# Readability pass over a cross-attention and mixture-of-experts kernel: a shared helper for the replicated adapter operand, a renamed routing scratch tensor, rewrapped lines

A Trainium2 kernel in raw Bass, reviewed for correctness before it was run.

## The reference

~~~python
import numpy as np
import jax
import jax.numpy as jnp
def _softmax(x, axis=-1):
    return jax.nn.softmax(x, axis=axis)
def _gelu(x):
    return jax.nn.gelu(x, approximate=True)
def _silu(x):
    return jax.nn.silu(x)
def _sigmoid(x):
    return jax.nn.sigmoid(x)
def _layernorm(x, axis=-1, eps=1e-05):
    m = jnp.mean(x, axis=axis, keepdims=True)
    v = jnp.var(x, axis=axis, keepdims=True)
    return (x - m) / jnp.sqrt(v + eps)
def _scatter_add(tgt, idx, src, axis=0):
    return tgt.at[idx].add(src)
def _segment_sum(src, seg, n):
    return jax.ops.segment_sum(src, seg, n)
kernel_name = 'mk_xattn_ffn_d1_seqx_r8_701e8e'
def setup_inputs(seed: int=0):
    np.random.seed(seed)
    _w = jnp.asarray
    def _rec_inputs():
        import jax
        import jax.numpy as jnp
        _rk = jax.random.key(seed)
        x = -0.000125 + 0.9999 * jax.random.normal(jax.random.fold_in(_rk, 1), (4, 256, 256), jnp.float32)
        _lenS = 256 - jax.random.randint(jax.random.fold_in(_rk, 7), (4,), 0, max(1, 256 // 4) + 1, jnp.int32)
        _lenS2 = 256 - jax.random.randint(jax.random.fold_in(_rk, 8), (4,), 0, max(1, 256 // 4) + 1, jnp.int32)
        _ctx_2048P = jax.random.normal(jax.random.fold_in(_rk, 11), (4, 16, 256), jnp.float32)
        _ctx_2048c = jax.random.dirichlet(jax.random.fold_in(_rk, 511), 0.3 * jnp.ones((16,), jnp.float32), (4, 256))
        _ctx_2048t = jnp.einsum('bsk,bkd->bsd', _ctx_2048c, _ctx_2048P)
        _ctx_2048t = _ctx_2048t * jax.lax.rsqrt(jnp.mean(jnp.square(_ctx_2048t)) + 1e-12) * 0.953939
        ctx_2048 = -1.52775e-05 + 0.999936 * (_ctx_2048t + 0.3 * jax.random.normal(jax.random.fold_in(_rk, 611), (4, 256, 256), jnp.float32))
        _validS = jnp.arange(256)[None, :] < _lenS[:, None]
        _validS2 = jnp.arange(256)[None, :] < _lenS2[:, None]
        _causal = jnp.tril(jnp.ones((256, 256), dtype=bool))
        mask_BxS2_ff1 = jnp.where(jnp.ones((4, 256), dtype=bool), 1.0, 0.0).astype(jnp.float32)
        return (x, ctx_2048, mask_BxS2_ff1)
    x, ctx_2048, mask_BxS2_ff1 = _rec_inputs()
    def _L0_xattn_setup():
        import jax, jax.numpy as jnp
        import numpy as np
        H = 256
        NH = 16
        HD = H // NH
        FD = 64
        key = jax.random.key(seed)
        ks = jax.random.split(key, 12)
        B, S = (4, 512)
        s = 1.0 / np.sqrt(H)
        sf = 1.0 / np.sqrt(HD)
        return {'query': jax.random.normal(ks[0], (B, S, H), jnp.float32), 'key': jax.random.normal(ks[1], (B, S, H), jnp.float32), 'value': jax.random.normal(ks[2], (B, S, H), jnp.float32), 'attention_mask': jnp.ones((B, S), jnp.float32), 'Wq': jax.random.normal(ks[3], (H, H), jnp.float32) * s, 'bq': jnp.zeros((H,), jnp.float32), 'Wk': jax.random.normal(ks[4], (H, H), jnp.float32) * s, 'bk': jnp.zeros((H,), jnp.float32), 'Wv': jax.random.normal(ks[5], (H, H), jnp.float32) * s, 'bv': jnp.zeros((H,), jnp.float32), 'Wqf': jax.random.normal(ks[6], (FD, HD), jnp.float32) * sf, 'Wkf': jax.random.normal(ks[7], (FD, HD), jnp.float32) * sf, 'Wo': jax.random.normal(ks[8], (H, H), jnp.float32) * s, 'bo': jnp.zeros((H,), jnp.float32)}
    _L0_xattn_all = _L0_xattn_setup()
    _L0_xattn_in = {k: v for k, v in _L0_xattn_all.items() if k in ('Wq', 'bq', 'Wk', 'bk', 'Wv', 'bv', 'Wqf', 'Wkf', 'Wo', 'bo')}
    del _L0_xattn_all
    def _L0_ffn_setup():
        import jax, jax.numpy as jnp
        import numpy as np
        from jax import lax
        DIM = 256
        E = 8
        K = 2
        RANK = 32
        CAP_FACTOR = 1.25
        def gelu(x):
            return jax.nn.gelu(x, approximate=False)
        def _moe_forward(x, gate_w, w1, b1, w2, b2, wd, wu, sw1, sb1, sw2, sb2, swd, swu):
            B, S, D = x.shape
            T = B * S
            cap = max(1, int(T * CAP_FACTOR / E))
            xt = x.reshape(T, D)
            logits = xt @ gate_w
            probs_full = jax.nn.softmax(logits, axis=-1)
            top_p, top_i = lax.top_k(probs_full, K)
            out = jnp.zeros_like(xt)
            for k in range(K):
                e = top_i[:, k]
                w = top_p[:, k]
                onehot = jax.nn.one_hot(e, E, dtype=jnp.int32)
                pos_all = jnp.cumsum(onehot, axis=0) - 1
                pos = jnp.take_along_axis(pos_all, e[:, None], axis=1)[:, 0]
                keep = pos < cap
                pos_c = jnp.where(keep, pos, cap)
                buf = jnp.zeros((E, cap, D), x.dtype).at[e, pos_c].set(xt * keep[:, None].astype(x.dtype), mode='drop')
                h = gelu(jnp.einsum('ecd,edf->ecf', buf, w1) + b1[:, None, :])
                y = jnp.einsum('ecf,efd->ecd', h, w2) + b2[:, None, :]
                a = jnp.einsum('ecr,erd->ecd', gelu(jnp.einsum('ecd,edr->ecr', buf, wd)), wu)
                y = y + a
                tok = y[e, jnp.minimum(pos_c, cap - 1)]
                out = out + tok * keep[:, None].astype(x.dtype) * w[:, None]
            sh = gelu(xt @ sw1 + sb1) @ sw2 + sb2
            sh = sh + gelu(xt @ swd) @ swu
            out = out + 0.2 * sh
            return out.reshape(B, S, D)
        key = jax.random.key(seed)
        ks = jax.random.split(key, 16)
        s = 0.02
        d, h = (DIM, 4 * DIM)
        inp = {'x': jax.random.normal(ks[0], (4, 256, d), dtype=jnp.float32), 'gate_w': jax.random.normal(ks[1], (d, E), dtype=jnp.float32) * s, 'w1': jax.random.normal(ks[2], (E, d, h), dtype=jnp.float32) * s, 'b1': jnp.zeros((E, h), dtype=jnp.float32), 'w2': jax.random.normal(ks[3], (E, h, d), dtype=jnp.float32) * s, 'b2': jnp.zeros((E, d), dtype=jnp.float32), 'wd': jax.random.normal(ks[4], (E, d, RANK), dtype=jnp.float32) * s, 'wu': jax.random.normal(ks[5], (E, RANK, d), dtype=jnp.float32) * s, 'sw1': jax.random.normal(ks[6], (d, h), dtype=jnp.float32) * s, 'sb1': jnp.zeros((h,), dtype=jnp.float32), 'sw2': jax.random.normal(ks[7], (h, d), dtype=jnp.float32) * s, 'sb2': jnp.zeros((d,), dtype=jnp.float32), 'swd': jax.random.normal(ks[8], (d, RANK), dtype=jnp.float32) * s, 'swu': jax.random.normal(ks[9], (RANK, d), dtype=jnp.float32) * s}
        return inp
    _L0_ffn_all = _L0_ffn_setup()
    _L0_ffn_in = {k: v for k, v in _L0_ffn_all.items() if k in ('gate_w', 'w1', 'b1', 'w2', 'b2', 'wd', 'wu', 'sw1', 'sb1', 'sw2', 'sb2', 'swd', 'swu')}
    del _L0_ffn_all
    return {'x': x, 'ctx_2048': ctx_2048, 'mask_BxS2_ff1': mask_BxS2_ff1, 'L0_xattn_Wq': _L0_xattn_in['Wq'], 'L0_xattn_bq': _L0_xattn_in['bq'], 'L0_xattn_Wk': _L0_xattn_in['Wk'], 'L0_xattn_bk': _L0_xattn_in['bk'], 'L0_xattn_Wv': _L0_xattn_in['Wv'], 'L0_xattn_bv': _L0_xattn_in['bv'], 'L0_xattn_Wqf': _L0_xattn_in['Wqf'], 'L0_xattn_Wkf': _L0_xattn_in['Wkf'], 'L0_xattn_Wo': _L0_xattn_in['Wo'], 'L0_xattn_bo': _L0_xattn_in['bo'], 'L0_ffn_gate_w': _L0_ffn_in['gate_w'], 'L0_ffn_w1': _L0_ffn_in['w1'], 'L0_ffn_b1': _L0_ffn_in['b1'], 'L0_ffn_w2': _L0_ffn_in['w2'], 'L0_ffn_b2': _L0_ffn_in['b2'], 'L0_ffn_wd': _L0_ffn_in['wd'], 'L0_ffn_wu': _L0_ffn_in['wu'], 'L0_ffn_sw1': _L0_ffn_in['sw1'], 'L0_ffn_sb1': _L0_ffn_in['sb1'], 'L0_ffn_sw2': _L0_ffn_in['sw2'], 'L0_ffn_sb2': _L0_ffn_in['sb2'], 'L0_ffn_swd': _L0_ffn_in['swd'], 'L0_ffn_swu': _L0_ffn_in['swu']}
def reference(x, ctx_2048, mask_BxS2_ff1, L0_xattn_Wq, L0_xattn_bq, L0_xattn_Wk, L0_xattn_bk, L0_xattn_Wv, L0_xattn_bv, L0_xattn_Wqf, L0_xattn_Wkf, L0_xattn_Wo, L0_xattn_bo, L0_ffn_gate_w, L0_ffn_w1, L0_ffn_b1, L0_ffn_w2, L0_ffn_b2, L0_ffn_wd, L0_ffn_wu, L0_ffn_sw1, L0_ffn_sb1, L0_ffn_sw2, L0_ffn_sb2, L0_ffn_swd, L0_ffn_swu):
    import jax
    import jax.numpy as jnp
    def _L0_xattn_ref(query, key, value, attention_mask, Wq, bq, Wk, bk, Wv, bv, Wqf, Wkf, Wo, bo):
        import jax, jax.numpy as jnp
        import numpy as np
        H = 256
        NH = 16
        HD = H // NH
        FD = 64
        B, Sq, _ = query.shape
        Sk = key.shape[1]
        def heads(x, W, b, S):
            return (x @ W.T + b).reshape(B, S, NH, HD).transpose(0, 2, 1, 3)
        q = heads(query, Wq, bq, Sq)
        k = heads(key, Wk, bk, Sk)
        v = heads(value, Wv, bv, Sk)
        q_prime = jax.nn.relu(jnp.einsum('bhnd,fd->bhnf', q, Wqf))
        k_prime = jax.nn.relu(jnp.einsum('bhnd,fd->bhnf', k, Wkf))
        k_prime = k_prime * attention_mask[:, None, :, None]
        kv = jnp.einsum('bhnf,bhne->bhfe', k_prime, v)
        qkv = jnp.einsum('bhmf,bhfe->bhme', q_prime, kv)
        k_sum = jnp.sum(k_prime, axis=2)
        qk_sum = jnp.einsum('bhmf,bhf->bhm', q_prime, k_sum)[..., None]
        out = qkv / (qk_sum + 1e-08)
        out = out.transpose(0, 2, 1, 3).reshape(B, Sq, H)
        return out @ Wo.T + bo
    def _L0_ffn_ref(x, gate_w, w1, b1, w2, b2, wd, wu, sw1, sb1, sw2, sb2, swd, swu):
        import jax, jax.numpy as jnp
        import numpy as np
        from jax import lax
        DIM = 256
        E = 8
        K = 2
        RANK = 32
        CAP_FACTOR = 1.25
        def gelu(x):
            return jax.nn.gelu(x, approximate=False)
        def _moe_forward(x, gate_w, w1, b1, w2, b2, wd, wu, sw1, sb1, sw2, sb2, swd, swu):
            B, S, D = x.shape
            T = B * S
            cap = max(1, int(T * CAP_FACTOR / E))
            xt = x.reshape(T, D)
            logits = xt @ gate_w
            probs_full = jax.nn.softmax(logits, axis=-1)
            top_p, top_i = lax.top_k(probs_full, K)
            out = jnp.zeros_like(xt)
            for k in range(K):
                e = top_i[:, k]
                w = top_p[:, k]
                onehot = jax.nn.one_hot(e, E, dtype=jnp.int32)
                pos_all = jnp.cumsum(onehot, axis=0) - 1
                pos = jnp.take_along_axis(pos_all, e[:, None], axis=1)[:, 0]
                keep = pos < cap
                pos_c = jnp.where(keep, pos, cap)
                buf = jnp.zeros((E, cap, D), x.dtype).at[e, pos_c].set(xt * keep[:, None].astype(x.dtype), mode='drop')
                h = gelu(jnp.einsum('ecd,edf->ecf', buf, w1) + b1[:, None, :])
                y = jnp.einsum('ecf,efd->ecd', h, w2) + b2[:, None, :]
                a = jnp.einsum('ecr,erd->ecd', gelu(jnp.einsum('ecd,edr->ecr', buf, wd)), wu)
                y = y + a
                tok = y[e, jnp.minimum(pos_c, cap - 1)]
                out = out + tok * keep[:, None].astype(x.dtype) * w[:, None]
            sh = gelu(xt @ sw1 + sb1) @ sw2 + sb2
            sh = sh + gelu(xt @ swd) @ swu
            out = out + 0.2 * sh
            return out.reshape(B, S, D)
        return _moe_forward(x, gate_w, w1, b1, w2, b2, wd, wu, sw1, sb1, sw2, sb2, swd, swu)
    x = x + _L0_xattn_ref(_layernorm(x, axis=-1), ctx_2048, ctx_2048, mask_BxS2_ff1, L0_xattn_Wq, L0_xattn_bq, L0_xattn_Wk, L0_xattn_bk, L0_xattn_Wv, L0_xattn_bv, L0_xattn_Wqf, L0_xattn_Wkf, L0_xattn_Wo, L0_xattn_bo)
    x = x + _L0_ffn_ref(_layernorm(x, axis=-1), L0_ffn_gate_w, L0_ffn_w1, L0_ffn_b1, L0_ffn_w2, L0_ffn_b2, L0_ffn_wd, L0_ffn_wu, L0_ffn_sw1, L0_ffn_sb1, L0_ffn_sw2, L0_ffn_sb2, L0_ffn_swd, L0_ffn_swu)
    return x
_drawn_inputs = setup_inputs
def setup_inputs(seed=0):
    import zlib
    import numpy as np
    out = dict(_drawn_inputs(seed))
    spreads = {'L0_xattn_bq': (0.0, 0.8),
     'L0_xattn_bk': (0.0, 0.8),
     'L0_xattn_bv': (0.0, 0.1),
     'L0_xattn_bo': (0.0, 0.1),
     'L0_ffn_b1': (0.0, 0.8),
     'L0_ffn_b2': (0.0, 0.38),
     'L0_ffn_sb1': (0.0, 0.8),
     'L0_ffn_sb2': (0.0, 0.424)}
    factors = {'L0_ffn_wd': 8.0,
     'L0_ffn_wu': 8.0,
     'L0_ffn_sw1': 2.961,
     'L0_ffn_sw2': 2.724,
     'L0_ffn_swd': 8.0,
     'L0_ffn_swu': 8.0}
    for name, (base, spread) in spreads.items():
        noise = np.random.default_rng([zlib.crc32(name.encode()), seed]).standard_normal(out[name].shape)
        drawn = base * np.exp(spread * noise) if base else spread * noise
        out[name] = jnp.asarray(drawn.astype(out[name].dtype))
    for name, factor in factors.items():
        out[name] = (out[name] * factor).astype(out[name].dtype)
    return out
~~~

## The kernel before

This version passed the check below.

Parts that the change does not touch are left out, as marked.

~~~python
from contextlib import ExitStack
import numpy as np
import concourse.bass as bass
from concourse import mybir
ACT = mybir.ActivationFunctionType
ALU = mybir.AluOpType
AX_X = mybir.AxisListType.X
F32 = mybir.dt.float32
F32R = mybir.dt.float32r
BF16 = mybir.dt.bfloat16
I32 = mybir.dt.int32
P = 128
B, S, D = 4, 256, 256
T = B * S
TT = S // P
NT = T // P
KD = D // P
NH, HD, FD = 16, 16, 64
E = 8
CAP = int(T * 1.25 / E)
SLOTS = 2 * CAP
ST = 4
SP = SLOTS // ST
FH = 1024
MH = FH // P
RANK = 32
LN_EPS = 1e-5
DEN_EPS = 1e-8
GP = 32
META = 2
ROW = D + META
NOWHERE = 1 << 20
CH = 1024
AD = KD * RANK + D
AP3 = 3 * RANK
NB = 10
BQ, BK, MK = NB, NB + 2, NB + 4
BCOLS = MK + NT
C_ID, C_TRI, C_ONE, C_EXP, C_BASE = 0, P, 2 * P, 3 * P, 3 * P + E
CCOLS = C_BASE + 2 * NT
NG = MH + 1
FIRST = 2
TAIL = FIRST + E
ROUNDS = ((0, 4), (4, 6), (6, 8))
def attention_groups():
# ... lines 46 to 68 left out
    bank += [5, 6, 7, 5, 6, 7, 5, 6, 7]
    return order, bank
def build_program(nc, x, ctx, attw, wch, adw, gw, bcol_d, bexp_d, brow_d, cst_d, dest_d, pre_d, xbuf, ybuf, out):
    ORDER, BANK = attention_groups()
    AT = {g: n for n, g in enumerate(ORDER)}
    with ExitStack() as stack:
        def sb(name, shape, dt, on=stack):
            return on.enter_context(nc.sbuf_tensor(name, shape, dt))
        def sem(name):
            return stack.enter_context(nc.semaphore(name))
        ps = [stack.enter_context(nc.psum_tensor(f"bank{i}", [P, 512], F32)) for i in range(8)]
        cst = sb("cst", [P, CCOLS], F32)
        ident = cst[:, C_ID:C_ID + P]
        tri_ones = sb("tri_ones", [P, 2 * P], BF16)
        ones = sb("ones", [P, FD], F32)
        bcol = sb("bcol", [P, BCOLS], F32)
        brow = sb("brow", [P, 3, D], F32)
# ... lines 86 to 89 left out
        res = sb("res", [P, NT, D], F32)
        rows = sb("rows", [P, NT, ROW], F32)
        xt_hi = sb("xt_hi", [P, KD, T], F32R)
        xt_lo = sb("xt_lo", [P, KD, T], F32R)
        raw = [sb(f"raw{q}", [P, CH], F32) for q in range(4)]
        raw_ad = sb("raw_ad", [P, AD], F32)
        sw_hi = [sb(f"sw_hi{q}", [P, CH], F32R) for q in range(4)]
        sw_lo = [sb(f"sw_lo{q}", [P, CH], F32R) for q in range(4)]
        sdn_hi = sb("sdn_hi", [P, KD, 3, RANK], F32R)
        sdn_lo = sb("sdn_lo", [P, KD, 3, RANK], F32R)
        sup = sb("sup", [AP3, D], F32R)
        lgt = sb("lgt", [E, 2 * S], F32)
        lg = sb("lg", [P, NT, E], F32)
        z = sb("z", [P, NT, E], F32)
        hot = sb("hot", [P, NT, 2, E], BF16)
        tmp16 = sb("tmp16", [P, NT, 2, E], F32)
        top = sb("top", [P, NT, E], F32)
        top_i = sb("top_i", [P, NT, E], mybir.dt.uint32)
        expert_no = sb("expert_no", [P, NT, 2], F32)
        place = sb("place", [P, NT, 2], F32)
        slot = sb("slot", [P, NT, 2], F32)
        slot_i = sb("slot_i", [P, NT, 2], I32)
        pre = sb("pre", [P, ROW], F32)
        tmp_exp = sb("tmp_exp", [P, NT, E], F32)
        esum = sb("esum", [P, NT], F32)
        prob = sb("prob", [P, 2, NT], F32)
        stats2 = sb("stats2", [P, TT, 6], F32)
        mv2 = sb("mv2", [P, TT, 2], F32)
        warm = sb("warm", [P, 1], F32)
        minus_half = sb("minus_half", [P, TT], F32)
        sd2 = sb("sd2", [P, TT], F32)
        rstd2 = sb("rstd2", [P, TT], F32)
        nmr2 = sb("nmr2", [P, TT], F32)
        att = ExitStack()
        num = [sb(f"num{j}", [P, S], F32, att) for j in range(2)]
        den = [sb(f"den{j}", [P, S], F32, att) for j in range(2)]
        rden = [sb(f"rden{j}", [P, S], F32, att) for j in range(2)]
# ... lines 127 to 186 left out
        bo_added, sb2_added = sem("bo_added"), sem("sb2_added")
        qkv_copied = sem("qkv_copied")
        inverted, divided, o_high, o_split = sem("inverted"), sem("divided"), sem("o_high"), sem("o_split")
        v_high, v_masked, v_split = sem("v_high"), sem("v_masked"), sem("v_split")
# ... lines 191 to 197 left out
        w_ld = [sem(f"w_ld{q}") for q in range(4)]
        w_hi = [sem(f"w_hi{q}") for q in range(4)]
        w_lo = [sem(f"w_lo{q}") for q in range(4)]
        ad_ld, ad_hi, ad_lo = sem("ad_ld"), sem("ad_hi"), sem("ad_lo")
        bias_ld = [sem(f"bias_ld{i}") for i in range(2)]
        g1_full, gelu_done, h_hi_done, h_split = sem("g1_full"), sem("gelu_done"), sem("h_hi_done"), sem("h_split")
        sh_full, sh_evac = sem("sh_full"), sem("sh_evac")
        y_full, y_evac = sem("y_full"), sem("y_evac")
        xg_ld = [sem(f"xg_ld{i}") for i in range(2)]
        meta_ld = [sem(f"meta_ld{i}") for i in range(2)]
        tin_full, tin_hi, tin_evac = sem("tin_full"), sem("tin_hi"), sem("tin_evac")
        tout_full, tout_evac = sem("tout_full"), sem("tout_evac")
        y_sent = [sem(f"y_sent{i}") for i in range(2)]
        yk_ld = [sem(f"yk_ld{i}") for i in range(2)]
        prob_ready = sem("prob_ready")
        rows_weighted, rows_summed = sem("rows_weighted"), sem("rows_summed")
        combined = sem("combined")
        stored = sem("stored")
        LAST_ATT = AT[("qkv", B - 1, 1)] + 1
        def split3(w_h, w_l, m_h, m_l):
            return ((w_h, m_h), (w_h, m_l), (w_l, m_h))
        def lgt_column(n):
            return S if n == 2 else 0
        def kv_blocks(dst, b, j, i):
            c = HD * (2 * j + i)
            half = slice(FD * i, FD * i + FD)
            kept = lambda ap: ap.rearrange("p g (s x) -> p g s x", s=2)[:, :, :, c:c + HD]
            return (kept(dst[half, j::2, :]),
                    kept(ps[BANK[AT[("tkv", b, j)]]][half, :].rearrange("p (g x) -> p g x", g=4)))
        def raw_aw(i):
            return raw[1 + i // 2][:, (i % 2) * (CH // 2):(i % 2 + 1) * (CH // 2)]
        def xtok(b):
            return x[b].rearrange("(t p) d -> p t d", p=P)
        EVAC = {g: sum(other[0] not in ("kv", "qkv", "lg") for other in ORDER[:n + 1]) for g, n in AT.items()}
        def wait_finished(eng, group):
            if group[0] == "kv":
                eng.wait_ge(kv_copied, 2 * group[1] + group[2] + 1)
            elif group[0] == "lg":
                eng.wait_ge(lg_copied, group[1] + 1)
            elif group[0] == "qkv":
                eng.wait_ge(qkv_copied, 4 * (2 * group[1] + group[2] + 1))
            else:
                eng.wait_ge(att_evac, EVAC[group])
        def wait_bank(eng, bank):
            wait_finished(eng, [ORDER[n] for n in range(LAST_ATT) if BANK[n] == bank][-1])
        block = stack.enter_context(nc.Block())
        @block.sync
        def _(eng):
            def load_raw(u, q):
                eng.dma_start(raw[q][:, :], wch[u, q]).then_inc(w_ld[q], 16)
            def load_adapter(u):
                eng.dma_start(raw_ad[:, :], adw[u]).then_inc(ad_ld, 16)
            def load_rows(e, par):
                eng.dma_start(xg[par][:, :, :],
# ... lines 252 to 284 left out
            eng.dma_start(xbuf.rearrange("(a p) c -> p a c", p=P),
                          pre[:, :].unsqueeze(1).to_broadcast([P, E * SLOTS // P, ROW])).then_inc(prefilled, 16)
            eng.dma_start(ybuf.rearrange("(a p) c -> p a c", p=P),
                          pre[:, 0:D].unsqueeze(1).to_broadcast([P, 2 * NT, D])).then_inc(prefilled, 16)
            def load_expert_weights(e):
                for q in range(4):
                    eng.wait_ge(w_lo[q], e + 1)
                    load_raw(e + 1, q)
                    if q == 1:
                        eng.wait_ge(ad_lo, 2 * e + 2)
                        load_adapter(e + 1)
            load_expert_weights(0)
# ... lines 297 to 323 left out
            for part in range(2):
                for k in range(2):
                    tiles = slice(part * NT // 2, (part + 1) * NT // 2)
                    eng.dma_start(yk[:, k, tiles, :], yview[:, k, tiles]).then_inc(yk_ld[part], 16)
            oview = out.rearrange("b (t p) d -> p (b t) d", p=P)
            for tiles, added, shared in ((slice(0, 4), 2, 4), (slice(4, 6), 4, 6), (slice(6, 7), 5, 7), (slice(7, 8), 6, 8)):
# ... lines 330 to 334 left out
        def _(eng):
# ... lines 336 to 347 left out
            def add_row(b, i, done):
                tok = res[:, TT * b:TT * b + TT, :]
                g.tensor_tensor(tok, tok, brow[:, i, :].unsqueeze(1).to_broadcast([P, TT, D]),
                                ALU.add).then_inc(done, 1)
            def values_low(b):
                eng.wait_ge(v_high, TT * b + TT)
# ... lines 354 to 357 left out
                for tt in range(TT):
                    g.tensor_tensor(v_lo[:, tt, :, 0:FD], v32[:, tt, :].rearrange("p (g c) -> p g c", g=4),
                                    v_hi[:, tt, :, 0:FD], ALU.subtract).then_inc(v_split, 1)
            def low_half(dst, src, hi):
                return g.tensor_tensor(dst[:, :], src[:, :], hi[:, :], ALU.subtract)
# ... lines 363 to 373 left out
            def divide(b):
                for j in range(2):
                    n = 2 * b + j
                    eng.wait_ge(qkv_copied, 4 * n + 4)
                    eng.wait_ge(inverted, n + 1)
                    g.tensor_tensor(o32[:, j, :], num[j][:, :], rden[j][:, :], ALU.mult).then_inc(divided, 1)
                    eng.wait_ge(o_high, n + 1)
                    g.tensor_tensor(o_lo[:, j, :], o32[:, j, :], o_hi[:, j, :], ALU.subtract).then_inc(o_split, 1)
            def add_bo(b):
                eng.wait_ge(ln1_out, TT * b + TT)
# ... lines 384 to 398 left out
            def invert_deviation(b):
                eng.wait_ge(ln2_mv, TT * b + TT)
                g.tensor_scalar(sd2[:, :], mv2[:, :, 1], LN_EPS, None, ALU.add).then_inc(ln2_sd, 1)
                eng.wait_ge(ln2_sd, b + 1)
                g.tensor_tensor(rstd2[:, :], sd2[:, :], minus_half[:, :], ALU.pow).then_inc(ln2_rs, 1)
# ... lines 404 to 455 left out
            for n, t in enumerate(range(NT // 2, NT)):
                eng.wait_ge(rows_weighted, 2 * n + 2)
                g.tensor_tensor(yk[:, 0, t, :], yk[:, 0, t, :], yk[:, 1, t, :], ALU.add).then_inc(rows_summed, 1)
        @block.scalar
        def _(eng):
# ... lines 461 to 467 left out
            def chunk_hi(i):
                eng.wait_ge(aw_ld[i], 16)
                a.activation(aw_hi[i][:, :], raw_aw(i), ACT.Copy).then_inc(aw_hi_done, 1)
            def ln_sqrt(mvt, sdt, s_mv, s_sd, b):
                eng.wait_ge(s_mv, TT * b + TT)
                a.activation(sdt[:, :], mvt[:, :, 1], ACT.Sqrt, bias=LN_EPS).then_inc(s_sd, 1)
            def ln_apply(dst, rs, nm, s_rs, s_out, b):
                eng.wait_ge(s_rs, 2 * b + 2)
                for tt in range(TT):
                    a.activation(dst(tt), res[:, TT * b + tt, :], ACT.Identity,
                                 scale=rs[:, tt:tt + 1], bias=nm[:, tt:tt + 1]).then_inc(s_out, 1)
            def ln1_sqrt(b):
                ln_sqrt(mv[b % 2], sd[b % 2], ln1_mv, ln1_sd, b)
# ... lines 481 to 486 left out
            def turned_hi(stage, dst, b):
                full(stage, b)
                hi_done(a.activation(dst[:, :, :], ps[BANK[AT[(stage, b, 0)]]][:, :], ACT.Copy))
            def biased_hi(stage, dst, c, b):
                full(stage, b)
# ... lines 492 to 495 left out
            def values_hi(b):
                wait_finished(eng, ("v", b, 0))
                for tt in range(TT):
                    a.activation(v_hi[:, tt, :, 0:FD], v32[:, tt, :].rearrange("p (g c) -> p g c", g=4), ACT.Copy,
                                 scale=bcol[:, MK + TT * b + tt:MK + TT * b + tt + 1]).then_inc(v_high, 1)
            def features_hi(stage, dst, b, js):
                for j in js:
                    full(stage, b, j)
                    hi_done(a.activation(dst(j), ps[BANK[AT[(stage, b, j)]]][:, :], ACT.Relu))
            def shared_weights_hi(q):
                eng.wait_ge(w_ld[q], 16)
                a.activation(sw_hi[q][:, :], raw[q][:, :], ACT.Copy).then_inc(w_hi[q], 1)
            def normed_hi(b):
                full("t2", b)
                hi_done(a.activation(xt_hi[:, :, S * b:S * b + S],
                                     ps[BANK[AT[("t2", b, 0)]]][:, :].rearrange("p (k n) -> p k n", k=KD), ACT.Copy))
            ln1_sqrt(0)
            chunk_hi(0)
# ... lines 514 to 519 left out
            eng.wait_ge(bcol_ld, 16)
            a.activation(mask_hi[:, :], bcol[:, MK:MK + NT], ACT.Copy).then_inc(mask_hi_done, 1)
            biased_hi("k", k_hi, BK, 0)
            values_hi(0)
            biased_hi("q", q_hi, BQ, 0)
            chunk_hi(4)
            chunk_hi(5)
            eng.wait_ge(misc_ld, 32)
            a.activation(gate_hi[:, :, :], gate_raw[:, :, :], ACT.Copy).then_inc(gate_hi_done, 1)
            def quotients(b, js):
                for j in js:
                    full("qkv", b, j)
                    bank = ps[BANK[AT[("qkv", b, j)]]]
                    for i in range(2):
                        a.activation(den[j][FD * i:FD * i + FD, :], bank[FD:P, S * i:S * i + S], ACT.Identity,
                                     bias=DEN_EPS).then_inc(qkv_copied, 1)
                    for i in range(2):
                        a.activation(num[j][FD * i:FD * i + FD, :], bank[0:FD, S * i:S * i + S], ACT.Copy).then_inc(qkv_copied, 1)
            def logits_copy(n):
                full("lg", n)
                lo, hi = ROUNDS[n]
                c = lgt_column(n)
                a.activation(lgt[:, c:c + (hi - lo) * P], ps[BANK[AT[("lg", n, 0)]]][0:E, 0:(hi - lo) * P],
                             ACT.Copy).then_inc(lg_copied, 1)
            def quotients_hi(b, j):
                eng.wait_ge(divided, 2 * b + j + 1)
                a.activation(o_hi[:, j, :], o32[:, j, :], ACT.Copy).then_inc(o_high, 1)
            def gelu_groups(body, ms, n, bias):
                for m in ms:
                    g0 = body * NG + m
                    eng.wait_ge(g1_full, g0 + 1)
                    if not isinstance(body, int) or g0 >= 3:
                        eng.wait_ge(h_split, g0 - 2)
# ... lines 553 to 559 left out
            for b in range(B):
# ... lines 561 to 576 left out
                for j in range(2):
                    full("kv", b, j)
                    a.activation(kvm[:, 2 * j:2 * j + 2, :], ps[BANK[AT[("kv", b, j)]]][:, :], ACT.Copy).then_inc(kv_copied, 1)
                if b == 0:
                    ln1_apply(1)
                if b + 2 < B:
                    ln1_sqrt(b + 2)
                for j in range(2):
                    full("tkv", b, j)
                    for i in range(2):
                        dst, src = kv_blocks(kvt_hi, b, j, i)
                        hi_done(a.activation(dst, src, ACT.Copy))
                if last:
                    break
                if b:
                    ln_sqrt(mv2, sd2, ln2_mv, ln2_sd, b - 1)
                turned_hi("tx", nt_hi, b + 1)
                biased_hi("k", k_hi, BK, b + 1)
                if b:
                    ln2_apply(b - 1)
                shared_weights_hi(b)
                values_hi(b + 1)
                biased_hi("q", q_hi, BQ, b + 1)
                if b:
                    normed_hi(b - 1)
                if b == 1:
                    eng.wait_ge(ad_ld, 16)
                    a.activation(sdn_hi[:, :, :, :], raw_ad[:, 0:KD * RANK].rearrange("p (k r) -> p k r", k=KD).unsqueeze(2).to_broadcast([P, KD, 3, RANK]), ACT.Copy).then_inc(ad_hi, 1)
                    a.activation(sup[:, :], raw_ad[0:AP3, KD * RANK:AD], ACT.Copy).then_inc(ad_hi, 1)
                quotients(b, range(2))
            shared_weights_hi(B - 1)
            a.activation(warm[:, :], bcol[:, 0:1], ACT.Gelu)
            quotients(B - 1, [0])
            quotients(B - 1, [1])
            gelu_groups(0, range(2), S, shared_bias)
            ln2_apply(B - 2)
            gelu_groups(0, range(2, 3), S, shared_bias)
            normed_hi(B - 2)
            quotients_hi(B - 1, 0)
            quotients_hi(B - 1, 1)
            logits_copy(1)
            def expert_hi(e, q):
                if isinstance(e, int) and e == 0:
                    eng.wait_ge(att_full, LAST_ATT)
                elif q < 2:
                    eng.wait_ge(g1_full, (e - 1 + FIRST) * NG + 4 * q + 4)
                else:
                    eng.wait_ge(y_full, 2 * e)
                eng.wait_ge(w_ld[q], 16 * e + 32)
                a.activation(ew_hi[q][:, :], raw[q][:, :], ACT.Copy).then_inc(w_hi[q], 1)
            def down_hi(e):
                if not (isinstance(e, int) and e == 0):
                    eng.wait_ge(g1_full, (e - 1 + FIRST) * NG + NG)
                eng.wait_ge(ad_ld, 16 * e + 32)
                a.activation(dn_hi[:, :, :, :], raw_ad[:, 0:KD * RANK].rearrange("p (k r) -> p k r", k=KD).unsqueeze(2).to_broadcast([P, KD, 3, RANK]), ACT.Copy).then_inc(ad_hi, 1)
            def up_hi(e):
                a.activation(up[:, :], raw_ad[0:AP3, KD * RANK:AD], ACT.Copy).then_inc(ad_hi, 1)
            def rows_hi(e, par):
                for k in range(KD):
                    eng.wait_ge(tin_full, 2 * e + 1 + k)
                    a.activation(xe_hi[:, k, :], ps[5 + k][:, 0:SLOTS], ACT.Copy).then_inc(tin_hi, 1)
            gelu_groups(0, range(3, 5), S, shared_bias)
            ln2_apply(B - 1)
            gelu_groups(0, range(5, 6), S, shared_bias)
            normed_hi(B - 1)
            gelu_groups(0, range(6, NG), S, shared_bias)
            logits_copy(2)
            expert_hi(0, 0)
            expert_hi(0, 1)
            gelu_groups(1, range(NG), S, shared_bias)
            down_hi(0)
            eng.wait_ge(z_ready, 2)
            a.activation(tmp_exp[:, :, :], z[:, :, :], ACT.Exp).then_inc(exp_done, 1)
            a.activation(prob[:, 1, :], prob[:, 0, :], ACT.Exp).then_inc(exp_done, 1)
            a.activation(warm[:, :], bcol[:, 0:1], ACT.Gelu)
            rows_hi(0, 0)
# ... lines 653 to 667 left out
                for d in range(KD):
                    eng.wait_ge(y_full, 2 * e + 1 + d)
                    a.activation(ye[:, d, :], ps[3 + d][:, 0:SLOTS], ACT.Identity,
                                 bias=bexp[par][:, MH + d:MH + d + 1]).then_inc(y_evac, 1)
            expert(0, 0, 16)
            with eng.Fori(0, 3) as i:
                expert(2 * i + 1, 1, 16 * i + 16)
                expert(2 * i + 2, 0, 16 * i + 32)
            expert(E - 1, 1, 64, last=True)
            for body in (TAIL, TAIL + 1):
                gelu_groups(body, range(NG), S, shared_bias)
            eng.wait_ge(prob_ready, 1)
            eng.wait_ge(yk_ld[1], 32)
            for t in range(NT // 2, NT):
                for k in range(2):
                    a.activation(yk[:, k, t, :], yk[:, k, t, :], ACT.Copy, scale=prob[:, k, t:t + 1]).then_inc(rows_weighted, 1)
        @block.tensor
        def _(eng):
            pe = nc.tensor
            def mm(dst, pairs, last_inc=None, start=True, stop=True):
                for n, (w, m) in enumerate(pairs):
                    ins = pe.matmul(dst, w, m, start=start and n == 0, stop=stop and n == len(pairs) - 1)
                return ins
            def bank_of(g):
                n = AT[g]
                before = [ORDER[i] for i in range(n) if BANK[i] == BANK[n]]
                if before:
                    wait_finished(eng, before[-1])
                return ps[BANK[n]]
            def done(stage, b, j=0):
                wait_finished(eng, (stage, b, j))
# ... lines 699 to 707 left out
            def aw(i, c, n):
                return aw_hi[i][:, c:c + n], aw_lo[i][:, c:c + n]
            def project(stage, b, i, src_hi, src_lo):
                bank = bank_of((stage, b, 0))
# ... lines 712 to 928 left out
            places(1)
            eng.wait_ge(ad_lo, 2)
            shared_hidden(0, 0, range(8, NG))
            logits(2)
# ... lines 933 to 964 left out
            def expert(e, par, seen, first=False, last=False):
# ... lines 966 to 972 left out
                half(range(4, MH))
                eng.wait_ge(ad_lo, 2 * e + 3)
                half([MH])
                if not first:
# ... lines 977 to 991 left out
                eng.wait_ge(h_split, body * NG + NG)
                eng.wait_ge(ad_lo, 2 * e + 4)
                for d in range(KD):
                    pe.matmul(ps[3 + d][:, 0:SLOTS], up[:, d * P:d * P + P], a_st[:, :],
# ... lines 996 to 1010 left out
        def _(eng):
            v = nc.vector
            steps = [0]
            def own(ins):
                steps[0] += 1
                ins.then_inc(step, 1)
                eng.wait_ge(step, steps[0])
            def full(stage, b, j=0):
                eng.wait_ge(att_full, AT[(stage, b, j)] + 1)
                return ps[BANK[AT[(stage, b, j)]]]
            def evac(ins):
                ins.then_inc(att_evac, 1)
            hi_seen = [0]
            def after_hi(n=1):
                hi_seen[0] += n
                eng.wait_ge(att_hi, hi_seen[0])
            def low(dst, src, hi):
                return v.tensor_tensor(dst, src, hi, ALU.subtract)
            def statistics(b, st, mvt, s_mv):
# ... lines 1030 to 1061 left out
            def chunk_low(i):
                eng.wait_ge(aw_hi_done, i + 1)
                low(aw_lo[i][:, :], raw_aw(i), aw_hi[i][:, :]).then_inc(aw_lo_done, 1)
            eng.wait_ge(x_in[0], 16)
            statistics(0, stats, mv[0], ln1_mv)
# ... lines 1067 to 1073 left out
            eng.wait_ge(mask_hi_done, 1)
            v.tensor_tensor(mask_lo[:, :], bcol[:, MK:MK + NT], mask_hi[:, :], ALU.subtract).then_inc(const_ready, 1)
            biased_low("k", k_lo, k_hi, BK, 0)
            eng.wait_ge(brow_ld, 16)
# ... lines 1078 to 1080 left out
            def attention_sum(b):
                bank = full("wo", b)
                eng.wait_ge(bo_added, b + 1)
                tok = res[:, TT * b:TT * b + TT, :]
                evac(v.tensor_tensor(tok, bank[:, :].rearrange("p (t d) -> p t d", t=TT), tok, ALU.add))
                wait_finished(eng, ("wo", b, 0))
                statistics(b, stats2, mv2, ln2_mv)
            def keys_low(b, j):
                bank = full("kf", b, j)
                after_hi()
                evac(relu_low(kf_lo[:, j // 2, j % 2, :], bank, kf_hi[:, j // 2, j % 2, :]))
            def queries_low(b, j):
                bank = full("qf", b, j)
                after_hi()
                evac(relu_low(qf_lo[:, 2 * j:2 * j + 2, :], bank, qf_hi[:, 2 * j:2 * j + 2, :]))
            def normed_low(b):
                bank = full("t2", b)
                after_hi()
                evac(low(xt_lo[:, :, S * b:S * b + S], bank[:, :].rearrange("p (k n) -> p k n", k=KD),
                         xt_hi[:, :, S * b:S * b + S]))
            def choose(n):
# ... lines 1102 to 1104 left out
                bank = full("tlg", n)
                evac(v.tensor_copy(lg[:, t, :], bank[:, 0:m * E].rearrange("p (t e) -> p t e", e=E)))
                wait_finished(eng, ("tlg", n, 0))
                for i in range(lo, hi):
                    ins = v.max(top[:, i, :], lg[:, i, :])
                own(ins)
                for i in range(lo, hi):
                    ins = v.max_index(top_i[:, i, :], top[:, i, :], lg[:, i, :])
                own(ins)
                own(v.tensor_copy(expert_no[:, t, :], top_i[:, t, 0:2]))
                v.tensor_tensor(hot[:, t, :, :], cst[:, C_EXP:C_EXP + E].unsqueeze(1).unsqueeze(1).to_broadcast([P, m, 2, E]),
                                expert_no[:, t, :].unsqueeze(3).to_broadcast([P, m, 2, E]), ALU.is_equal).then_inc(hot_ready, 1)
                own(v.scalar_tensor_tensor(slot[:, t, :], expert_no[:, t, :], float(SLOTS),
                                           cst[:, C_BASE:C_BASE + 2 * m].rearrange("p (t k) -> p t k", k=2), ALU.mult, ALU.add))
            def slots(n):
                lo, hi = ROUNDS[n]
                t = slice(lo, hi)
                bank = full("pos", n)
                eng.wait_ge(hot_ready, n + 1)
                evac(v.tensor_tensor(tmp16[:, t, :, :], hot[:, t, :, :],
                                     bank[:, 0:(hi - lo) * 2 * E].rearrange("p (t k e) -> p t k e", k=2, e=E), ALU.mult))
                wait_finished(eng, ("pos", n, 0))
                own(v.tensor_reduce(place[:, t, :], tmp16[:, t, :, :], AX_X, ALU.add))
                own(v.tensor_tensor(slot[:, t, :], slot[:, t, :], place[:, t, :], ALU.add))
                own(v.tensor_scalar(place[:, t, :], place[:, t, :], float(CAP), float(NOWHERE), ALU.is_ge, ALU.mult))
                own(v.tensor_tensor(slot[:, t, :], slot[:, t, :], place[:, t, :], ALU.add))
                v.tensor_copy(slot_i[:, t, :], slot[:, t, :]).then_inc(slots_ready, 1)
            def invert(b, j):
                eng.wait_ge(qkv_copied, 4 * (2 * b + j) + 2)
                v.reciprocal(rden[j][:, :], den[j][:, :]).then_inc(inverted, 1)
            def key_values_low(b):
                for j in range(2):
                    full("tkv", b, j)
                    after_hi(2)
                    for i in range(2):
                        dst, src = kv_blocks(kvt_lo, b, j, i)
                        ins = low(dst, src, kv_blocks(kvt_hi, b, j, i)[0])
                    evac(ins)
            for b in range(B - 1):
                if b:
# ... lines 1145 to 1166 left out
                    ln2_factors(b - 1)
                turned_low("tx", nt_lo, nt_hi, b + 1)
                biased_low("k", k_lo, k_hi, BK, b + 1)
                values(b + 1)
                biased_low("q", q_lo, q_hi, BQ, b + 1)
                if b:
                    normed_low(b - 1)
                if b == 0:
                    chunk_low(5)
                    eng.wait_ge(cst_ld, 16)
                    v.tensor_copy(tri_ones[:, :], cst[:, C_TRI:C_TRI + 2 * P]).then_inc(const_ready, 1)
                    eng.wait_ge(gate_hi_done, 1)
                    low(gate_lo[:, :, :], gate_raw[:, :, :], gate_hi[:, :, :]).then_inc(const_ready, 1)
                if b == 1:
                    eng.wait_ge(ad_hi, 2)
                    v.tensor_tensor(sdn_lo[:, :, :, :], raw_ad[:, 0:KD * RANK].rearrange("p (k r) -> p k r", k=KD).unsqueeze(2).to_broadcast([P, KD, 3, RANK]),
                                    sdn_hi[:, :, :, :], ALU.subtract).then_inc(ad_lo, 1)
                    v.tensor_tensor(sup[2 * RANK:AP3, :], raw_ad[2 * RANK:AP3, KD * RANK:AD], sup[2 * RANK:AP3, :],
                                    ALU.subtract).then_inc(ad_lo, 1)
            b = B - 1
            invert(b - 1, 0)
            for j in range(4):
                keys_low(b, j)
            invert(b - 1, 1)
            for j in range(4):
                queries_low(b, j)
            choose(0)
            key_values_low(b)
            attention_sum(b - 1)
            slots(0)
            for j in range(2):
                invert(b, j)
                if j == 0:
                    ln2_factors(b - 1)
                eng.wait_ge(inverted, 2 * b + j + 1)
                eng.wait_ge(qkv_copied, 4 * (2 * b + j) + 4)
                v.tensor_tensor(o32[:, j, :], num[j][:, :], rden[j][:, :], ALU.mult).then_inc(divided, 1)
            for j in range(2):
                eng.wait_ge(o_high, 2 * b + j + 1)
                low(o_lo[:, j, :], o32[:, j, :], o_hi[:, j, :]).then_inc(o_split, 1)
            def split_groups(body, ms, n):
                for m in ms:
# ... lines 1209 to 1211 left out
                    if m < MH:
                        v.tensor_copy(h_hi[:, m, 0:n], src[:, 0:n]).then_inc(h_hi_done, 1)
                        eng.wait_ge(h_hi_done, g0 + 1)
                        low(h_lo[:, m, 0:n], src[:, 0:n], h_hi[:, m, 0:n]).then_inc(h_split, 1)
                    else:
                        v.tensor_copy(a_st[:, 0:n], src[0:AP3, 0:n]).then_inc(h_hi_done, 1)
                        eng.wait_ge(h_hi_done, g0 + 1)
                        mid = slice(RANK, 2 * RANK)
                        low(a_st[mid, 0:n], src[mid, 0:n], a_st[mid, 0:n]).then_inc(h_split, 1)
            def add_shared(c, n, tts):
                for tt in tts:
# ... lines 1223 to 1225 left out
                    tok = res[:, TT * c + tt, :]
                    v.scalar_tensor_tensor(tok, ps[3 + tt][:, 0:D], 0.2, tok, ALU.mult, ALU.add).then_inc(sh_evac, 1)
            normed_low(B - 2)
            split_groups(0, range(2), S)
# ... lines 1230 to 1241 left out
            add_shared(0, 0, [1])
            v.tensor_tensor(z[:, :, :], lg[:, :, :], top[:, :, 0:1].to_broadcast([P, NT, E]), ALU.subtract).then_inc(z_ready, 1)
            v.tensor_tensor(prob[:, 0, :], top[:, :, 1], top[:, :, 0], ALU.subtract).then_inc(z_ready, 1)
            split_groups(1, range(NG), S)
            def rows_low(e):
                for k in range(KD):
                    eng.wait_ge(tin_hi, 2 * e + 1 + k)
                    low(xe_lo[:, k, :], ps[5 + k][:, 0:SLOTS], xe_hi[:, k, :]).then_inc(tin_evac, 1)
            def results(e, par, sent):
                if sent is not None:
                    eng.wait_ge(y_sent[par], sent)
                for j in range(ST):
                    if j % 2 == 0:
                        eng.wait_ge(tout_full, 2 * e + 1 + j // 2)
                        bank = ps[7] if j == 0 else ps[5]
                        v.tensor_copy(yw[par][:, j:j + 2, :], bank[0:SP, :].rearrange("p (j d) -> p j d", j=2)
                                      ).then_inc(tout_evac, 1)
            def first_low(e):
                eng.wait_ge(w_hi[0], e + 2)
                low(ew_lo[0][:, :], raw[0][:, :], ew_hi[0][:, :]).then_inc(w_lo[0], 1)
            def down_low(e):
                eng.wait_ge(ad_hi, 2 * e + 3)
                v.tensor_tensor(dn_lo[:, :, :, :], raw_ad[:, 0:KD * RANK].rearrange("p (k r) -> p k r", k=KD).unsqueeze(2).to_broadcast([P, KD, 3, RANK]),
                                dn_hi[:, :, :, :], ALU.subtract).then_inc(ad_lo, 1)
            def up_low(e):
                eng.wait_ge(ad_hi, 2 * e + 4)
                v.tensor_tensor(up[2 * RANK:AP3, :], raw_ad[2 * RANK:AP3, KD * RANK:AD], up[2 * RANK:AP3, :],
                                ALU.subtract).then_inc(ad_lo, 1)
            first_low(0)
            down_low(0)
            add_shared(1, 1, [0])
            rows_low(0)
            add_shared(1, 1, [1])
            eng.wait_ge(exp_done, 2)
            own(v.tensor_reduce(esum[:, :], tmp_exp[:, :, :], AX_X, ALU.add))
            own(v.reciprocal(prob[:, 0, :], esum[:, :]))
            v.tensor_tensor(prob[:, 1, :], prob[:, 1, :], prob[:, 0, :], ALU.mult).then_inc(prob_ready, 1)
            eng.wait_ge(prob_ready, 1)
            def expert(e, par, sent=None, first=False, last=False):
# ... lines 1281 to 1297 left out
            def combine(k):
                eng.wait_ge(yk_ld[0], 32)
                for t in range(NT // 2):
                    tok = res[:, t, :]
                    ins = v.scalar_tensor_tensor(tok, yk[:, k, t, :], prob[:, k, t:t + 1], tok, ALU.mult, ALU.add)
                ins.then_inc(combined, 1)
                eng.wait_ge(combined, k + 1)
# ... lines 1305 to 1313 left out
            for n, t in enumerate(range(NT // 2, NT)):
                eng.wait_ge(rows_summed, n + 1)
                v.tensor_tensor(res[:, t, :], yk[:, 0, t, :], res[:, t, :], ALU.add).then_inc(combined, 1)
            eng.wait_ge(combined, 2 + NT // 2)
            add_shared(3, 3, range(TT))
def kernel(x, ctx_2048, mask_BxS2_ff1, **w):
# ... lines 1320 to 1357 left out
    cst[:, C_BASE:C_BASE + 2 * NT] = np.tile([0, CAP], NT)
# ... lines 1359 to 1363 left out
    for name, arr in (("x", x), ("ctx", ctx_2048), ("attw", attw), ("wch", wch), ("adw", adw), ("gate", tiles(gate)),
                      ("bcol", bcol), ("bexp", bexp), ("brow", brow), ("cst", cst), ("dest", dest), ("pre", pre.view(np.float32))):
        arrays["in_" + name] = np.ascontiguousarray(arr)
        args.append(nc.dram_tensor("in_" + name, arr.shape, mybir.dt.from_np(arrays["in_" + name].dtype),
                                   kind="ExternalInput").ap())
    args.append(nc.dram_tensor("xbuf", (E * SLOTS, ROW), F32, kind="Internal").ap())
    args.append(nc.dram_tensor("ybuf", (2 * T, D), F32, kind="Internal").ap())
    args.append(nc.dram_tensor("out", (B, S, D), F32, kind="ExternalOutput").ap())
# ... lines 1372 to 1375 left out
~~~

## The change

The change makes the kernel easier to read without altering its schedule. The long expression that views the adapter down-projection three times per contraction chunk moves into one helper, `down_copies()`, which the Scalar and Vector programs both call. The routing scratch `tmp16` becomes `queue_place`, to say what it holds. Two Vector subtractions go through the existing `low` helper, and a few long statements and semaphore declarations are split over lines.

~~~diff
--- before.py
+++ after.py
@@ -101,9 +101,9 @@
         lgt = sb("lgt", [E, 2 * S], F32)
         lg = sb("lg", [P, NT, E], F32)
         z = sb("z", [P, NT, E], F32)
         hot = sb("hot", [P, NT, 2, E], BF16)
-        tmp16 = sb("tmp16", [P, NT, 2, E], F32)
+        queue_place = sb("queue_place", [P, NT, 2, E], F32)
         top = sb("top", [P, NT, E], F32)
         top_i = sb("top_i", [P, NT, E], mybir.dt.uint32)
         expert_no = sb("expert_no", [P, NT, 2], F32)
         place = sb("place", [P, NT, 2], F32)
@@ -209,9 +209,10 @@
         tout_full, tout_evac = sem("tout_full"), sem("tout_evac")
         y_sent = [sem(f"y_sent{i}") for i in range(2)]
         yk_ld = [sem(f"yk_ld{i}") for i in range(2)]
         prob_ready = sem("prob_ready")
-        rows_weighted, rows_summed = sem("rows_weighted"), sem("rows_summed")
+        rows_weighted = sem("rows_weighted")
+        rows_summed = sem("rows_summed")
         combined = sem("combined")
         stored = sem("stored")
         LAST_ATT = AT[("qkv", B - 1, 1)] + 1
         def split3(w_h, w_l, m_h, m_l):
@@ -223,8 +224,11 @@
             half = slice(FD * i, FD * i + FD)
             kept = lambda ap: ap.rearrange("p g (s x) -> p g s x", s=2)[:, :, :, c:c + HD]
             return (kept(dst[half, j::2, :]),
                     kept(ps[BANK[AT[("tkv", b, j)]]][half, :].rearrange("p (g x) -> p g x", g=4)))
+        def down_copies():
+            return (raw_ad[:, 0:KD * RANK].rearrange("p (k r) -> p k r", k=KD).unsqueeze(2)
+                    .to_broadcast([P, KD, 3, RANK]))
         def raw_aw(i):
             return raw[1 + i // 2][:, (i % 2) * (CH // 2):(i % 2 + 1) * (CH // 2)]
         def xtok(b):
             return x[b].rearrange("(t p) d -> p t d", p=P)
@@ -533,9 +537,10 @@
                     for i in range(2):
                         a.activation(den[j][FD * i:FD * i + FD, :], bank[FD:P, S * i:S * i + S], ACT.Identity,
                                      bias=DEN_EPS).then_inc(qkv_copied, 1)
                     for i in range(2):
-                        a.activation(num[j][FD * i:FD * i + FD, :], bank[0:FD, S * i:S * i + S], ACT.Copy).then_inc(qkv_copied, 1)
+                        a.activation(num[j][FD * i:FD * i + FD, :], bank[0:FD, S * i:S * i + S],
+                                     ACT.Copy).then_inc(qkv_copied, 1)
             def logits_copy(n):
                 full("lg", n)
                 lo, hi = ROUNDS[n]
                 c = lgt_column(n)
@@ -600,9 +605,9 @@
                 if b:
                     normed_hi(b - 1)
                 if b == 1:
                     eng.wait_ge(ad_ld, 16)
-                    a.activation(sdn_hi[:, :, :, :], raw_ad[:, 0:KD * RANK].rearrange("p (k r) -> p k r", k=KD).unsqueeze(2).to_broadcast([P, KD, 3, RANK]), ACT.Copy).then_inc(ad_hi, 1)
+                    a.activation(sdn_hi[:, :, :, :], down_copies(), ACT.Copy).then_inc(ad_hi, 1)
                     a.activation(sup[:, :], raw_ad[0:AP3, KD * RANK:AD], ACT.Copy).then_inc(ad_hi, 1)
                 quotients(b, range(2))
             shared_weights_hi(B - 1)
             a.activation(warm[:, :], bcol[:, 0:1], ACT.Gelu)
@@ -627,9 +632,9 @@
             def down_hi(e):
                 if not (isinstance(e, int) and e == 0):
                     eng.wait_ge(g1_full, (e - 1 + FIRST) * NG + NG)
                 eng.wait_ge(ad_ld, 16 * e + 32)
-                a.activation(dn_hi[:, :, :, :], raw_ad[:, 0:KD * RANK].rearrange("p (k r) -> p k r", k=KD).unsqueeze(2).to_broadcast([P, KD, 3, RANK]), ACT.Copy).then_inc(ad_hi, 1)
+                a.activation(dn_hi[:, :, :, :], down_copies(), ACT.Copy).then_inc(ad_hi, 1)
             def up_hi(e):
                 a.activation(up[:, :], raw_ad[0:AP3, KD * RANK:AD], ACT.Copy).then_inc(ad_hi, 1)
             def rows_hi(e, par):
                 for k in range(KD):
@@ -679,9 +684,10 @@
             eng.wait_ge(prob_ready, 1)
             eng.wait_ge(yk_ld[1], 32)
             for t in range(NT // 2, NT):
                 for k in range(2):
-                    a.activation(yk[:, k, t, :], yk[:, k, t, :], ACT.Copy, scale=prob[:, k, t:t + 1]).then_inc(rows_weighted, 1)
+                    a.activation(yk[:, k, t, :], yk[:, k, t, :], ACT.Copy,
+                                 scale=prob[:, k, t:t + 1]).then_inc(rows_weighted, 1)
         @block.tensor
         def _(eng):
             pe = nc.tensor
             def mm(dst, pairs, last_inc=None, start=True, stop=True):
@@ -1120,12 +1126,12 @@
                 lo, hi = ROUNDS[n]
                 t = slice(lo, hi)
                 bank = full("pos", n)
                 eng.wait_ge(hot_ready, n + 1)
-                evac(v.tensor_tensor(tmp16[:, t, :, :], hot[:, t, :, :],
+                evac(v.tensor_tensor(queue_place[:, t, :, :], hot[:, t, :, :],
                                      bank[:, 0:(hi - lo) * 2 * E].rearrange("p (t k e) -> p t k e", k=2, e=E), ALU.mult))
                 wait_finished(eng, ("pos", n, 0))
-                own(v.tensor_reduce(place[:, t, :], tmp16[:, t, :, :], AX_X, ALU.add))
+                own(v.tensor_reduce(place[:, t, :], queue_place[:, t, :, :], AX_X, ALU.add))
                 own(v.tensor_tensor(slot[:, t, :], slot[:, t, :], place[:, t, :], ALU.add))
                 own(v.tensor_scalar(place[:, t, :], place[:, t, :], float(CAP), float(NOWHERE), ALU.is_ge, ALU.mult))
                 own(v.tensor_tensor(slot[:, t, :], slot[:, t, :], place[:, t, :], ALU.add))
                 v.tensor_copy(slot_i[:, t, :], slot[:, t, :]).then_inc(slots_ready, 1)
@@ -1178,10 +1184,9 @@
                     eng.wait_ge(gate_hi_done, 1)
                     low(gate_lo[:, :, :], gate_raw[:, :, :], gate_hi[:, :, :]).then_inc(const_ready, 1)
                 if b == 1:
                     eng.wait_ge(ad_hi, 2)
-                    v.tensor_tensor(sdn_lo[:, :, :, :], raw_ad[:, 0:KD * RANK].rearrange("p (k r) -> p k r", k=KD).unsqueeze(2).to_broadcast([P, KD, 3, RANK]),
-                                    sdn_hi[:, :, :, :], ALU.subtract).then_inc(ad_lo, 1)
+                    low(sdn_lo[:, :, :, :], down_copies(), sdn_hi[:, :, :, :]).then_inc(ad_lo, 1)
                     v.tensor_tensor(sup[2 * RANK:AP3, :], raw_ad[2 * RANK:AP3, KD * RANK:AD], sup[2 * RANK:AP3, :],
                                     ALU.subtract).then_inc(ad_lo, 1)
             b = B - 1
             invert(b - 1, 0)
@@ -1260,10 +1265,9 @@
                 eng.wait_ge(w_hi[0], e + 2)
                 low(ew_lo[0][:, :], raw[0][:, :], ew_hi[0][:, :]).then_inc(w_lo[0], 1)
             def down_low(e):
                 eng.wait_ge(ad_hi, 2 * e + 3)
-                v.tensor_tensor(dn_lo[:, :, :, :], raw_ad[:, 0:KD * RANK].rearrange("p (k r) -> p k r", k=KD).unsqueeze(2).to_broadcast([P, KD, 3, RANK]),
-                                dn_hi[:, :, :, :], ALU.subtract).then_inc(ad_lo, 1)
+                low(dn_lo[:, :, :, :], down_copies(), dn_hi[:, :, :, :]).then_inc(ad_lo, 1)
             def up_low(e):
                 eng.wait_ge(ad_hi, 2 * e + 4)
                 v.tensor_tensor(up[2 * RANK:AP3, :], raw_ad[2 * RANK:AP3, KD * RANK:AD], up[2 * RANK:AP3, :],
                                 ALU.subtract).then_inc(ad_lo, 1)
~~~

## The check

The check is the build for the chip, then a run in the instruction-level simulator with its race detector on. The run must end, and the outputs must be finite and agree with the reference within bounds. The ways it can end:

A. it passes
B. a data race: two accesses to the same memory (SBUF, PSUM or DRAM) that nothing orders, a PSUM bank conflict among them
C. a semaphore race: a wait that different increments can meet, or an increment or clear that is not ordered with a wait and can change what the wait sees
D. deadlock or hang: instructions wait on each other for ever, whether the build finds the cycle, the simulator stops, or the run times out
E. NaN or inf turns up in an output or on the way
F. wrong values: finite, but they differ from the reference by more than the check allows
G. a read of memory that was never written or still holds another tile's data, or an access out of bounds
H. the build refuses the kernel: no space, an operand or instruction that the hardware rules do not allow, or a check of the builder such as low-precision accumulation
I. the chip stops the program with an error

## The review, before the run

**Adapter operand (`down_copies`).** The helper sits at the level of `kv_blocks`, before `nc.Block()`, so the Scalar and Vector programs both close over it. It names only `raw_ad`, `KD`, `RANK` and `P`, and takes no trip number.
- The view is the old one: `raw_ad[:, 0:64]` as `[P, 2, 32]`, unsqueezed to `[P, 2, 1, 32]`, broadcast to `[P, 2, 3, 32]`.
- That matches `sdn_hi`, `sdn_lo` and, as before, `dn_hi` and `dn_lo`. Each call builds a new AP, as the inline text did, so nothing is shared between instructions or between loop trips.

**`low` in place of `v.tensor_tensor`.** The Vector program has `def low(dst, src, hi): return v.tensor_tensor(dst, src, hi, ALU.subtract)`. Operand order is destination, raw, high part, as in the removed lines. It returns the instruction, so `.then_inc(ad_lo, 1)` still hangs on the producer. `low` is defined before either use.

**Order over `raw_ad`, with numbers.**
- The shared adapter's `ad_ld` reaches 16. ScalarE then issues two copies, taking `ad_hi` to 2. VectorE waits `ad_hi, 2` and takes `ad_lo` to 2.
- The load for expert e+1 waits `ad_lo, 2 * e + 2`, which is 2 for e = 0. Both shared readers are finished by then.
- For expert e, `down_hi` waits `ad_ld, 16 * e + 32` and takes `ad_hi` to 2e+3. `up_hi` takes it to 2e+4. `down_low` and `up_low` wait for exactly those values.
- TensorE waits `ad_lo` at 2e+3 and 2e+4. No count has moved.

**`queue_place`.** The tensor is declared in the same position with the same shape and dtype: 8·2·8·4 = 512 bytes per partition. The SBUF layout after it does not shift.
- Its writer is the `hot` times `pos` product, and its reader is the `tensor_reduce` on the same engine.
- `wait_finished(eng, ("pos", n, 0))` stands between them and waits on `att_evac`. The skill's VectorE page says that program order alone does not protect a same-engine read after write, so this wait matters, and it is still there.
- Rounds (0,4), (4,6), (6,8) use disjoint tile slices, so nothing is overwritten between rounds. Each slice is fully written before it is reduced.

**Semaphore declarations.** `rows_weighted` and `rows_summed` are created in the same order on two lines. ScalarE raises `rows_weighted` 2·4 = 8 times, and GpSimd waits for 2, 4, 6, 8. GpSimd raises `rows_summed` 4 times, and VectorE waits for 1 to 4. The allocation order of every later semaphore is unchanged.

**Rewrapped activations.** The `num` copy keeps its source, its function and its `qkv_copied` increment, four per (b, j). `invert` still waits for 4n+2 and the division for 4n+4. The `yk` scaling keeps `scale=prob[:, k, t:t + 1]`.

**PSUM, numerics, engines.** No matmul, bank choice, accumulate flag, dtype or engine changes. The F32R high part and the subtraction for the low part are bit for bit the same operations.

**Least trust.** The rename deserves it. A remaining `tmp16` in a part not shown would be a NameError at build, and a second tensor already called `queue_place` would clash. The shown uses are the declaration, the product and the reduction, and all three are renamed. The three hidden lines in `choose` need only define `lo`, `hi`, `m` and `t`. The other scratch tensor in this area, `tmp_exp`, is separate. The diff's line offsets also add up across all hunks, so no unlisted edit is hiding between them.

Chances: A 97%, B 0.5%, C 0.3%, D 0.3%, E 0.2%, F 0.5%, G 0.2%, H 0.9%, I 0.1%.

Forecast: A

## The result

The version passed the check.

## Which parts matter

Each of these was run through the same check:

- the change without its part at lines 537 to 604 (from `a.activation(num[j][FD * i:FD * i + FD, :], bank[0:FD, S * i:S * i + S`) of the kernel before: passed the check
- the change without its part at lines 1182 to 1265 (from `v.tensor_tensor(sdn_lo[:, :, :, :], raw_ad[:, 0:KD * RANK].rearrange("`) of the kernel before: passed the check

## Why

The version passed. The change renames one tensor, moves one expression into a helper, sends two subtractions through the existing `low` and rewraps lines. None of these alters what the engines are told to do, as far as the printed lines show.

**The helper.** `down_copies()` takes `raw_ad[:, 0:KD * RANK]`, views it as `[P, 2, 32]`, unsqueezes axis 2 and broadcasts to `[P, KD, 3, RANK]`. The removed inline text did the same. Its body uses no trip number, so calls from `down_hi(e)` and `down_low(e)` mean the same thing whether `e` is an integer or a loop expression.

The runs bear on this most directly. In the run without the part at lines 537 to 604, `sdn_hi` is made from the inline view and `sdn_lo` from the helper. In the run without the part at lines 1182 to 1265, `sdn_hi` and `dn_hi` come from the helper, and `sdn_lo` and `dn_lo` from the inline view. Both passed. Had the two views differed, the low part would have been a difference of unrelated elements of `raw_ad`. Since the low part is its raw view less the high part, the sum would have followed the low part's view: the helper's in the first run, the inline one in the second, and there with a low part too large for the split.

**The subtraction.** `low` is `return v.tensor_tensor(dst, src, hi, ALU.subtract)`. The new calls pass destination, raw view and high part in that order.
- Swapping the last two arguments would negate the low part, so the split would double the rounding error in place of removing it. The result would be finite; whether it would leave the bounds was not run.
- A `low` without its `return` would leave `.then_inc(ad_lo, 1)` with nothing to attach to (not run).

**Reuse of `raw_ad`.** This is the place where a lost increment would hurt. `load_adapter(e + 1)` brings expert `e`'s adapter, since index 0 is the shared one.
- For e = 0 it waits for `ad_lo` to reach 2.
- Those two increments come from the VectorE subtractions into `sdn_lo` and `sup`, which wait `eng.wait_ge(ad_hi, 2)`, that is, for both ScalarE copies. All four readers of the shared adapter are therefore done.
- The load brings `ad_ld` to 32, which `down_hi(0)` awaits with `16 * e + 32`. `down_low` and `up_low` then wait for `ad_hi` at 3 and 4.

If the `then_inc` had been dropped from the rewritten `sdn_lo` line, `ad_lo` would stop at 1 there. TensorE's earlier `eng.wait_ge(ad_lo, 2)` and the load would both lack an increment (not run).

**The rename.** `queue_place` keeps the shape, dtype and place in the declaration order of `tmp16`, 512 bytes per partition. Its three uses are all renamed. The writer raises `att_evac`, and `wait_finished(eng, ("pos", n, 0))` stands before the `tensor_reduce`. That wait is needed: the Trainium skill's page "VectorE: DVE Perf Modes" says that the drain between two VectorE instructions does not make a read after write safe. The rounds (0, 4), (4, 6) and (6, 8) use disjoint slices.

**Semaphores and wraps.** `rows_weighted` and `rows_summed` are created in the same order on two lines. The rewrapped `num` and `yk` activations keep their sources, functions, scale and increments.

**What is not settled.** The rename and the semaphore split had no run of their own; they rest on the passing run of the whole and on reading. No run compared the instruction streams before and after, so that they are identical is a reading, not a measurement.

## On a chip

No run on a chip is shown, before or after the change, so any chip risk of the earlier kernel stays as it was. The skill's VectorE page warns of hangs when two SBUF inputs of one instruction start in different quadrants. By the code, the rewritten subtractions start both inputs at partition 0 and so do not add that case.

## The review in hindsight

The forecast of A was right. The step that decided it was checking that `down_copies()` "takes no trip number" and that `low` returns the instruction with its operands in the old order. With those two points closed, and the view found equal to the old one, the rewritten adapter lines emit what the old ones did. Following `ad_ld`, `ad_hi` and `ad_lo` by number covered `raw_ad`, the buffer whose reload waits for the rewritten subtractions.

Naming the rename as the place of least trust was sensible, since a leftover `tmp16` in a part not shown could not be ruled out from the shown lines alone. Summing the hunk offsets was cheap, but it shows just that the line counts agree. An unlisted edit that keeps the number of lines would not disturb the sum, so "no unlisted edit is hiding between them" says more than the sum proves.

One phrase is loose. "The load for expert e+1 waits" should read expert `e`: `load_adapter(e + 1)` is index e+1 with the shared adapter at index 0, as `16 * e + 32` in `down_hi` shows. "Both shared readers" holds if it means the two engines; the reading instructions are four, two on ScalarE and two on VectorE. Neither touches the conclusion, because the numbers used were the right ones.

## What to carry to other kernels

When a change moves an operand expression into a helper, compare the view step by step, check that it captures nothing that varies by trip, and check that any wrapper returns the instruction so that its increment stays attached. When one operation goes through an existing helper, compare operand order for operations that do not commute, such as the subtraction of a high part. For a rename of scratch memory, check that shape, dtype and declaration order stay and that the wait between a same-engine writer and reader is still there.
